# Node-window width of the edge aggregation in a two-layer graph kernel (attention, then SAGE)

A Trainium2 kernel in raw Bass, reviewed for correctness before it was run.

## The reference

~~~python
import numpy as np
import jax
import jax.numpy as jnp
def _softmax(x, axis=-1):
    return jax.nn.softmax(x, axis=axis)
def _gelu(x):
    return jax.nn.gelu(x, approximate=True)
def _silu(x):
    return jax.nn.silu(x)
def _sigmoid(x):
    return jax.nn.sigmoid(x)
def _layernorm(x, axis=-1, eps=1e-05):
    m = jnp.mean(x, axis=axis, keepdims=True)
    v = jnp.var(x, axis=axis, keepdims=True)
    return (x - m) / jnp.sqrt(v + eps)
def _scatter_add(tgt, idx, src, axis=0):
    return tgt.at[idx].add(src)
def _segment_sum(src, seg, n):
    return jax.ops.segment_sum(src, seg, n)
kernel_name = 'mk_gnn_preln_d2_gnn_r8_723199'
def setup_inputs(seed: int=0):
    np.random.seed(seed)
    _w = jnp.asarray
    def _rec_inputs():
        import jax
        import jax.numpy as jnp
        _gk = jax.random.key(seed)
        x = -0.0001006 + 1 * jax.random.normal(jax.random.fold_in(_gk, 1), (12500, 96), jnp.float32)
        src = jax.random.randint(jax.random.fold_in(_gk, 2), (200000,), 0, 12500, jnp.int32)
        dst = jax.random.randint(jax.random.fold_in(_gk, 3), (200000,), 0, 12500, jnp.int32)
        _o = jnp.argsort(dst, stable=True)
        src = src[_o]
        dst = dst[_o]
        edge_attr_96 = 5.93493e-05 + 1.00006 * jax.random.normal(jax.random.fold_in(_gk, 11), (200000, 96), jnp.float32)
        return (x, src, dst, edge_attr_96)
    x, src, dst, edge_attr_96 = _rec_inputs()
    def _L0_gnn_setup():
        import jax, jax.numpy as jnp
        import numpy as np
        N_NODES = 6250
        N_EDGES = 100000
        IN_DIM = 96
        NUM_HEADS = 8
        HEAD_DIM = IN_DIM // NUM_HEADS
        key = jax.random.key(seed)
        ks = jax.random.split(key, 11)
        s = 1.0 / np.sqrt(IN_DIM)
        return {'x': jax.random.normal(ks[0], (N_NODES, IN_DIM), dtype=jnp.float32), 'edge_index': jax.random.randint(ks[1], (2, N_EDGES), 0, N_NODES, dtype=jnp.int64), 'edge_attr': jax.random.normal(ks[2], (N_EDGES, IN_DIM), dtype=jnp.float32), 'Wq': jax.random.normal(ks[3], (IN_DIM, IN_DIM), dtype=jnp.float32) * s, 'bq': jax.random.normal(ks[4], (IN_DIM,), dtype=jnp.float32) * s, 'Wk': jax.random.normal(ks[5], (IN_DIM, IN_DIM), dtype=jnp.float32) * s, 'bk': jax.random.normal(ks[6], (IN_DIM,), dtype=jnp.float32) * s, 'We': jax.random.normal(ks[7], (IN_DIM, IN_DIM), dtype=jnp.float32) * s, 'be': jax.random.normal(ks[8], (IN_DIM,), dtype=jnp.float32) * s, 'Wv': jax.random.normal(ks[9], (IN_DIM, IN_DIM), dtype=jnp.float32) * s, 'bv': jax.random.normal(ks[10], (IN_DIM,), dtype=jnp.float32) * s}
    _L0_gnn_all = _L0_gnn_setup()
    _L0_gnn_in = {k: v for k, v in _L0_gnn_all.items() if k in ('Wq', 'bq', 'Wk', 'bk', 'We', 'be', 'Wv', 'bv')}
    del _L0_gnn_all
    def _L1_gnn_setup():
        import jax, jax.numpy as jnp
        import numpy as np
        BN_EPS = 1e-05
        key = jax.random.key(seed)
        ks = jax.random.split(key, 5)
        N, E, D = (6250, 100000, 96)
        x = jax.random.normal(ks[0], (N, D), dtype=jnp.float32)
        edge_index = jax.random.randint(ks[1], (2, E), 0, N, dtype=jnp.int64)
        Wl = jax.random.normal(ks[2], (D, D), dtype=jnp.float32) / np.sqrt(D)
        bl = jnp.zeros((D,), dtype=jnp.float32)
        Wr = jax.random.normal(ks[3], (D, D), dtype=jnp.float32) / np.sqrt(D)
        gamma = jnp.ones((D,), dtype=jnp.float32)
        beta = jnp.zeros((D,), dtype=jnp.float32)
        return {'x': x, 'edge_index': edge_index, 'Wl': Wl, 'bl': bl, 'Wr': Wr, 'gamma': gamma, 'beta': beta}
    _L1_gnn_all = _L1_gnn_setup()
    _L1_gnn_in = {k: v for k, v in _L1_gnn_all.items() if k in ('Wl', 'bl', 'Wr', 'gamma', 'beta')}
    del _L1_gnn_all
    return {'x': x, 'src': src, 'dst': dst, 'edge_attr_96': edge_attr_96, 'L0_gnn_Wq': _L0_gnn_in['Wq'], 'L0_gnn_bq': _L0_gnn_in['bq'], 'L0_gnn_Wk': _L0_gnn_in['Wk'], 'L0_gnn_bk': _L0_gnn_in['bk'], 'L0_gnn_We': _L0_gnn_in['We'], 'L0_gnn_be': _L0_gnn_in['be'], 'L0_gnn_Wv': _L0_gnn_in['Wv'], 'L0_gnn_bv': _L0_gnn_in['bv'], 'L1_gnn_Wl': _L1_gnn_in['Wl'], 'L1_gnn_bl': _L1_gnn_in['bl'], 'L1_gnn_Wr': _L1_gnn_in['Wr'], 'L1_gnn_gamma': _L1_gnn_in['gamma'], 'L1_gnn_beta': _L1_gnn_in['beta']}
def reference(x, src, dst, edge_attr_96, L0_gnn_Wq, L0_gnn_bq, L0_gnn_Wk, L0_gnn_bk, L0_gnn_We, L0_gnn_be, L0_gnn_Wv, L0_gnn_bv, L1_gnn_Wl, L1_gnn_bl, L1_gnn_Wr, L1_gnn_gamma, L1_gnn_beta):
    import jax
    import jax.numpy as jnp
    def _L0_gnn_ref(x, edge_index, edge_attr, Wq, bq, Wk, bk, We, be, Wv, bv):
        import jax, jax.numpy as jnp
        import numpy as np
        N_NODES = 6250
        N_EDGES = 100000
        IN_DIM = 96
        NUM_HEADS = 8
        HEAD_DIM = IN_DIM // NUM_HEADS
        N = x.shape[0]
        H, D = (NUM_HEADS, HEAD_DIM)
        Q_h = (x @ Wq + bq).reshape(N, H, D)
        K_h = (x @ Wk + bk).reshape(N, H, D)
        V_h = (x @ Wv + bv).reshape(N, H, D)
        E = (edge_attr @ We + be).reshape(-1, H, D)
        src_idx = edge_index[0]
        dst_idx = edge_index[1]
        src = K_h[src_idx]
        dest = Q_h[dst_idx]
        score = src * dest / jnp.sqrt(jnp.asarray(D, x.dtype))
        score = score * E
        score = jnp.exp(jnp.clip(score.sum(-1, keepdims=True), -5.0, 5.0))
        msg = V_h[src_idx] * score
        wV = jax.ops.segment_sum(msg, dst_idx, num_segments=N)
        Z = jax.ops.segment_sum(score, dst_idx, num_segments=N)
        h_out = wV / (Z + 1e-06)
        return h_out.reshape(N, H * D)
    def _L1_gnn_ref(x, edge_index, Wl, bl, Wr, gamma, beta):
        import jax, jax.numpy as jnp
        import numpy as np
        BN_EPS = 1e-05
        N = x.shape[0]
        src, dst = (edge_index[0], edge_index[1])
        msg_sum = jax.ops.segment_sum(x[src], dst, num_segments=N)
        deg = jax.ops.segment_sum(jnp.ones_like(src, dtype=x.dtype), dst, num_segments=N)
        neigh_mean = msg_sum / jnp.maximum(deg, 1.0)[:, None]
        h = jnp.einsum('nd,od->no', neigh_mean, Wl) + bl + jnp.einsum('nd,od->no', x, Wr)
        mu = h.mean(axis=0)
        var = h.var(axis=0)
        h = (h - mu) * jax.lax.rsqrt(var + BN_EPS) * gamma + beta
        return jax.nn.relu(h)
    edge_index = jnp.stack([src, dst])
    h = jnp.maximum(_layernorm(x, axis=-1), 0.0)
    x = x + _L0_gnn_ref(h, edge_index, edge_attr_96, L0_gnn_Wq, L0_gnn_bq, L0_gnn_Wk, L0_gnn_bk, L0_gnn_We, L0_gnn_be, L0_gnn_Wv, L0_gnn_bv)
    h = jnp.maximum(_layernorm(x, axis=-1), 0.0)
    x = x + _L1_gnn_ref(h, edge_index, L1_gnn_Wl, L1_gnn_bl, L1_gnn_Wr, L1_gnn_gamma, L1_gnn_beta)
    return x
_drawn_inputs = setup_inputs
def setup_inputs(seed=0):
    import zlib
    import numpy as np
    out = dict(_drawn_inputs(seed))
    spreads = {'L1_gnn_bl': (0.0, 0.8), 'L1_gnn_gamma': (1.0, 0.2), 'L1_gnn_beta': (0.0, 0.1)}
    factors = {'L0_gnn_bq': 5.029, 'L0_gnn_bk': 4.815, 'L0_gnn_be': 7.062}
    for name, (base, spread) in spreads.items():
        noise = np.random.default_rng([zlib.crc32(name.encode()), seed]).standard_normal(out[name].shape)
        drawn = base * np.exp(spread * noise) if base else spread * noise
        out[name] = jnp.asarray(drawn.astype(out[name].dtype))
    for name, factor in factors.items():
        out[name] = (out[name] * factor).astype(out[name].dtype)
    return out
~~~

## The kernel before

This version passed the check below.

Parts that the change does not touch are left out, as marked.

~~~python
from contextlib import ExitStack
import concourse.bass as bass
from concourse import mybir
F32 = mybir.dt.float32
I32 = mybir.dt.int32
ALU = mybir.AluOpType
ACT = mybir.ActivationFunctionType
AX_X = mybir.AxisListType.X
P = 128
HEADS = 8
WIN = 64
TILES = 4
ROWS = P * TILES
RING = 4
EPS = 1e-5
Z_EPS = 1e-6
CLIP = 5.0
def graph_attention_then_sage_kernel(nc, x, src, dst, edge_attr, Wq, bq, Wk, bk, We, be, Wv, bv,
                                     Wl, bl, Wr, gamma, beta, out):
    N, D = x.shape
    E = src.shape[0]
    DH = D // HEADS
    KV = 2 * D
    MSG = D + HEADS
    NB = -(-(-(-E // ROWS)) // RING) * RING
    G = -(-N // ROWS)
    NT = G * TILES
    NPAD = G * ROWS
    FULL = N // P
    REST = N - FULL * P
    LASTB = NB - RING
    QCH = NB // 4
    assert G % 2 == 1 and NB % 4 == 0 and QCH <= P and N + WIN <= NPAD
    def start_of(b):
        return min(b * ROWS, E - ROWS) if isinstance(b, int) else b * ROWS
    def repeated_partitions(b):
        return min(max(b * ROWS - (E - ROWS), 0), ROWS) // TILES
    kv_tab = nc.dram_tensor("kv_tab", [NPAD, KV], F32, kind="Internal").ap()
    q_tab = nc.dram_tensor("q_tab", [NPAD, D], F32, kind="Internal").ap()
    h1_tab = nc.dram_tensor("h1_tab", [NPAD, D], F32, kind="Internal").ap()
    def node_rows(table, g):
        return table[bass.ds(g * ROWS, ROWS), :].rearrange("(t p) f -> p t f", p=P)
    def edges(vec, b):
        return vec[bass.ds(start_of(b), ROWS)]
    with ExitStack() as ctx:
        def sb(name, shape, dt=F32):
            return ctx.enter_context(nc.sbuf_tensor(name, shape, dt))
        def sem(name):
            return ctx.enter_context(nc.semaphore(name))
        x_sb = sb("x_sb", [P, NT, D])
        h_sb = sb("h_sb", [P, NT, D])
        acc = sb("acc", [MSG, NPAD])
        ident = sb("ident", [P, P])
        ones = sb("ones", [P, P])
        eps = sb("eps", [P, 1])
        iota_w = sb("iota_w", [P, WIN])
        iota_p = sb("iota_p", [P, 1])
        wkv = sb("wkv", [D + 1, KV])
        wq = sb("wq", [D + 1, D])
        we = sb("we", [D + 1, D])
        wl_in = sb("wl_in", [D, D])
        wr_in = sb("wr_in", [D, D])
        wl = sb("wl", [D + 1, D + 1])
        wr = sb("wr", [D + 1, D])
        gamma_b = sb("gamma_b", [P, D])
        beta_b = sb("beta_b", [P, D])
        dst_rel0 = sb("dst_rel0", [P, NB, TILES])
        dst_rel = sb("dst_rel", [P, NB, TILES])
        win_node = sb("win_node", [P, NB])
        base_i = sb("base_i", [1, NB], I32)
        span_i = sb("span_i", [1, 1], I32)
        h_flat = h_sb[:, :, :].rearrange("p t f -> p (t f)")
        SET = NB * TILES
        dst_i = h_flat[:, 0:SET].bitcast(I32).rearrange("p (b t) -> p b t", t=TILES)
        dst_f = h_flat[:, SET:2 * SET].rearrange("p (b t) -> p b t", t=TILES)
        dst_mn = h_flat[:, 2 * SET:2 * SET + NB]
        dst_mx = h_flat[:, 2 * SET + NB:2 * SET + 2 * NB]
        col_mn = h_flat[:, 2 * SET + 2 * NB:2 * SET + 2 * NB + 4]
        col_mx = h_flat[:, 2 * SET + 2 * NB + 4:2 * SET + 2 * NB + 8]
        diag_mn = h_flat[:, 3 * SET:3 * SET + NB]
        diag_mx = h_flat[:, 3 * SET + NB:3 * SET + 2 * NB]
        base_b = h_flat[:, 3 * SET + 2 * NB:3 * SET + 3 * NB]
        span_b = h_flat[:, 3 * SET + 3 * NB:3 * SET + 4 * NB]
        span_m = h_flat[:, 4 * SET:4 * SET + 1]
        iota_pi = h_flat[:, 4 * SET + 1:4 * SET + 2].bitcast(I32)
        iota_i = h_flat[:, 5 * SET:5 * SET + WIN].bitcast(I32)
        kvg = sb("kvg", [P, RING, TILES * KV])
        kv_slot = [kvg[:, k, :].rearrange("p (t f) -> p t f", f=KV) for k in range(RING)]
        h1_slot = [kvg[:, k, 0:TILES * (D + 1)].rearrange("p (t f) -> p t f", f=D + 1) for k in range(RING)]
        idx = sb("idx", [P, RING, TILES], I32)
        ea = sb("ea", [P, RING, TILES, D])
        dst_row = sb("dst_row", [WIN, RING, ROWS], I32)
        q_win = sb("q_win", [WIN, RING, D])
        ea_t = sb("ea_t", [D + 1, 2, ROWS])
        sel = sb("sel", [P, 2, TILES, WIN])
        sel_t = sb("sel_t", [WIN, 2, TILES, P])
        prod = sb("prod", [P, TILES * D])
        score = sb("score", [P, TILES * HEADS])
        msg = sb("msg", [P, 2, TILES, MSG])
        node_sum = sb("node_sum", [P, 2, TILES])
        node_sq = sb("node_sq", [P, 2, TILES])
        centred = sb("centred", [P, 2, TILES, D])
        squares = msg[:, :, :, 0:D]
        normed = sb("normed", [P, 2, TILES, D])
        h_t = sb("h_t", [D + 1, 2, ROWS])
        kv_out = sb("kv_out", [P, 2, TILES, KV])
        q_out = sb("q_out", [P, 2, TILES, D])
        acc_st = kv_out
        rz = sb("rz", [P, 2, TILES * HEADS])
        mean_b = prod[:, 0:D]
        scale_b = prod[:, D:2 * D]
        acc_stage = [acc_st[:, k, :, :].rearrange("p t f -> p (t f)")[:, 0:ROWS] for k in range(2)]
        bank = [ctx.enter_context(nc.psum_tensor(f"bank{i}", [P, 512], F32)) for i in range(8)]
        b_tr, b_e, b_q, b_agg = bank[0:2], bank[2:4], bank[4:6], bank[6:8]
        s_const = sem("s_const")
        s_x = sem("s_x")
        s_dst = sem("s_dst")
        s_idx = [sem(f"s_idx{k}") for k in range(RING)]
        s_ea = [sem(f"s_ea{k}") for k in range(RING)]
        s_dstrow = [sem(f"s_dstrow{k}") for k in range(RING)]
        s_qwin = [sem(f"s_qwin{k}") for k in range(RING)]
        s_kv = [sem(f"s_kv{k}") for k in range(RING)]
        s_idx1 = [sem(f"s_idx1{k}") for k in range(RING)]
        s_h1g = [sem(f"s_h1g{k}") for k in range(RING)]
        s_gate = sem("s_gate")
        s_pool = sem("s_pool")
        s_iota = sem("s_iota")
        s_wt = sem("s_wt")
        s_wt_sb = sem("s_wt_sb")
        s_norm_step = sem("s_norm_step")
        s_win_step = sem("s_win_step")
        s_mid_step = sem("s_mid_step")
        s_lin_step = sem("s_lin_step")
        s_bn_step = sem("s_bn_step")
        s_fin_step = sem("s_fin_step")
        s_sq = sem("s_sq")
        s_std = sem("s_std")
        s_normed = sem("s_normed")
        s_ht_ps = sem("s_ht_ps")
        s_ht = sem("s_ht")
        s_kvq = sem("s_kvq")
        s_stage_v = sem("s_stage_v")
        s_stage_a = sem("s_stage_a")
        s_kvst = [sem(f"s_kvst{k}") for k in range(2)]
        s_qst = [sem(f"s_qst{k}") for k in range(2)]
        s_mn_t = sem("s_mn_t")
        s_diag = sem("s_diag")
        s_bc = sem("s_bc")
        s_base = sem("s_base")
        s_ea_ps = sem("s_ea_ps")
        s_ea_t = sem("s_ea_t")
        s_e = sem("s_e")
        s_q = sem("s_q")
        s_sel_t = sem("s_sel_t")
        s_kq = sem("s_kq")
        s_kqe = sem("s_kqe")
        s_dot = sem("s_dot")
        s_clip = sem("s_clip")
        s_exp = sem("s_exp")
        s_msg = sem("s_msg")
        s_agg = sem("s_agg")
        s_acc = sem("s_acc")
        s_pass = sem("s_pass")
        s_ones_col = sem("s_ones_col")
        s_mst = sem("s_mst")
        s_mt = sem("s_mt")
        s_hout = sem("s_hout")
        s_msq = sem("s_msq")
        s_mstd = sem("s_mstd")
        s_mnormed = sem("s_mnormed")
        s_h1 = sem("s_h1")
        s_h1st = [sem(f"s_h1st{k}") for k in range(2)]
        s_acc0 = sem("s_acc0")
        s_sel1 = sem("s_sel1")
        s_agg1 = sem("s_agg1")
        s_acc1 = sem("s_acc1")
        s_pass1 = sem("s_pass1")
        s_fst = sem("s_fst")
        s_h1ld = [sem(f"s_h1ld{k}") for k in range(2)]
        s_fht_ps = sem("s_fht_ps")
        s_fht = sem("s_fht")
        s_lin = sem("s_lin")
        s_hh = sem("s_hh")
        s_sum = sem("s_sum")
        s_mean = sem("s_mean")
        s_cent = sem("s_cent")
        s_fsq = sem("s_fsq")
        s_var = sem("s_var")
        s_bsq = sem("s_bsq")
        s_bstd = sem("s_bstd")
        s_o = sem("s_o")
        s_out = [sem(f"s_out{k}") for k in range(2)]
        CONSTS = 13
        PADDED, IDENTITY, EPSILON, CORNER, ONE_ROWS, IOTAS, CLEARED = 1, 3, 5, 7, 9, 11, 12
        X_LOADS = 4
        x_load_tiles = FULL // X_LOADS
        def windows(eng):
            eng.wait_ge(s_base, 1)
            return (eng.value_load(span_i[0:1, 0:1], min_val=0, max_val=N - 1) >> 6) + 1
        def base_of(eng, b, w):
            first = eng.value_load(base_i[0:1, bass.ds(b, 1)], min_val=0, max_val=N - 1)
            node = first + w * WIN
            return (node + (node > N) * (N - node)).with_bounds(min_val=0, max_val=N)
        def edge_steps(eng, w, step):
            def one(b, k, j):
                step(b, k, w * NB + b, w * (NB // RING) + j,
                     isinstance(b, int) and b == 0, isinstance(b, int) and b == NB - 1)
            for k in range(RING):
                one(k, k, 0)
            with eng.Fori(1, NB // RING - 1) as j:
                for k in range(RING):
# ... lines 212 to 234 left out
        def _(sp):
# ... lines 236 to 271 left out
            with sp.Fori(0, windows(sp)) as w:
                def load(b, k, n, turn, first, last):
# ... lines 274 to 277 left out
                    sp.dma_start(dst_row[:, k, :], edges(dst, b).rearrange("(a e) -> a e", a=1)
                                 .to_broadcast([WIN, ROWS])).then_inc(s_dstrow[k], 16)
                    sp.dma_start(q_win[:, k, :], q_tab[bass.ds(base_of(sp, b, w), WIN), :]).then_inc(s_qwin[k], 16)
                edge_steps(sp, w, load)
            def store_h1(g, k, j):
# ... lines 283 to 311 left out
        def _(pool):
# ... lines 313 to 325 left out
            made(pool.memset(ea_t[D:D + 1, :, :], 1.0))
            made(pool.iota(iota_i[:, :], pattern=[[1, WIN]], base=0, channel_multiplier=0))
            made(pool.iota(iota_pi[:, :], pattern=[[0, 1]], base=0, channel_multiplier=1))
            made(pool.memset(acc[:, :], 0.0))
# ... lines 330 to 369 left out
        def _(pe):
# ... lines 371 to 407 left out
            with pe.Fori(0, windows(pe)) as w:
# ... lines 409 to 414 left out
                def aggregate(k, n):
                    pe.wait_ge(s_msg, n + 1 + RING)
                    pe.wait_ge(s_acc, n + 1)
                    for t in range(TILES):
                        mm = pe.matmul(b_agg[k % 2][0:MSG, 0:WIN], msg[:, k % 2, t, :], sel[:, k % 2, t, :],
                                       start=(t == 0), stop=(t == TILES - 1))
                    mm.then_inc(s_agg, 1)
# ... lines 422 to 453 left out
            with pe.Fori(0, windows(pe)) as w:
                def step1(b, k, n, turn, first, last):
# ... lines 456 to 458 left out
                    for t in range(TILES):
                        mm = pe.matmul(b_agg[k % 2][0:D + 1, 0:WIN], h1_slot[k][:, t, :], sel[:, k % 2, t, :],
                                       start=(t == 0), stop=(t == TILES - 1))
                    mm.then_inc(s_agg1, 1)
# ... lines 463 to 558 left out
        def _(dve):
# ... lines 560 to 571 left out
            SPREAD_STEPS = 4
            NORM_STEPS = SPREAD_STEPS + 1
# ... lines 574 to 621 left out
            step(nc.vector.tensor_copy(base_i[0:1, :], base_b[0:1, :]))
            step(nc.vector.tensor_scalar(win_node[:, :], base_b, iota_p[:, 0:1], -float(WIN), ALU.add, ALU.add))
            step(nc.vector.tensor_tensor(dst_rel0[:, :, :], dst_f,
                                         base_b.unsqueeze(2).to_broadcast([P, NB, TILES]), ALU.subtract))
            step(nc.vector.tensor_scalar(dst_rel0[:, :, :], dst_rel0[:, :, :], float(WIN), None, ALU.add))
            for b in range(E // ROWS, NB):
                rep = repeated_partitions(b)
# ... lines 629 to 632 left out
            def move_windows(done, w, turned):
                nc.vector.tensor_scalar(dst_rel[:, :, :], dst_rel[:, :, :], float(WIN), None,
                                        ALU.subtract).then_inc(done, 1)
                if turned:
                    nc.vector.tensor_scalar(win_node[:, :], win_node[:, :], float(WIN), None,
                                            ALU.add).then_inc(done, 1)
                dve.wait_ge(done, (w + 1) * (2 if turned else 1))
            def select(b, k):
                return nc.vector.tensor_tensor(
                    sel[:, k % 2, :, :], iota_w[:, :].unsqueeze(1).to_broadcast([P, TILES, WIN]),
                    dst_rel[:, bass.ds(b, 1), :].rearrange("p a t -> p (a t)").unsqueeze(2).to_broadcast([P, TILES, WIN]),
                    ALU.is_equal)
            def add_sums(b, k, w, n, rows, s_from, credit, s_done):
                at = acc[0:rows, bass.ds(base_of(dve, b, w), WIN)]
                dve.wait_ge(s_from, n + 1 + credit)
                dve.wait_ge(s_done, n + 2)
                dve.sem_inc(s_gate, 1)
                nc.vector.tensor_tensor(at, at, b_agg[k % 2][0:rows, 0:WIN], ALU.add).then_inc(s_done, 1)
            dve.wait_ge(s_pool, CLEARED)
            with dve.Fori(0, windows(dve)) as w:
                move_windows(s_pass, w, True)
                def select_t(b, k, n, turn):
# ... lines 655 to 657 left out
                    nc.vector.tensor_scalar(sel_t[:, k % 2, :, :], dst_row[:, k, :].rearrange("w (p t) -> w t p", t=TILES),
                                            win_node[0:WIN, bass.ds(b, 1)], None, ALU.is_equal).then_inc(s_sel_t, 1)
                def step(b, k, n, turn, first, last):
                    if first:
# ... lines 662 to 692 left out
            SUM_STEPS = 3
# ... lines 694 to 728 left out
            LIN_STEPS = 3
# ... lines 730 to 760 left out
            FIN_STEPS = 2
# ... lines 762 to 771 left out
_INS = ['x', 'src', 'dst', 'edge_attr_96', 'L0_gnn_Wq', 'L0_gnn_bq', 'L0_gnn_Wk', 'L0_gnn_bk', 'L0_gnn_We', 'L0_gnn_be',
        'L0_gnn_Wv', 'L0_gnn_bv', 'L1_gnn_Wl', 'L1_gnn_bl', 'L1_gnn_Wr', 'L1_gnn_gamma', 'L1_gnn_beta']
def kernel(**inputs):
# ... lines 775 to 780 left out
    for name in _INS:
        a = _np.ascontiguousarray(inputs[name])
        arrays[f"in_{name}_dram"] = a
        args.append(nc.dram_tensor(f"in_{name}_dram", a.shape, _mybir.dt.from_np(a.dtype), kind="ExternalInput").ap())
    out = nc.dram_tensor("out_0_dram", arrays["in_x_dram"].shape, _mybir.dt.float32, kind="ExternalOutput").ap()
# ... lines 786 to 789 left out
~~~

## The change

The kernel walks edges sorted by destination in blocks of 512. It aggregates each block with one-hot matmuls into a window of consecutive destination nodes that starts at the block's smallest node. The change narrows that window from 64 to 32 nodes, about what 512 edges cover at 16 edges per node. This halves the selection tiles, the moving columns of the aggregation matmuls, the query rows loaded and the accumulator adds. Blocks that reach further are meant to be covered by further trips of the window loop.

~~~diff
--- before.py
+++ after.py
@@ -7,9 +7,9 @@
 ACT = mybir.ActivationFunctionType
 AX_X = mybir.AxisListType.X
 P = 128
 HEADS = 8
-WIN = 64
+WIN = 32
 TILES = 4
 ROWS = P * TILES
 RING = 4
 EPS = 1e-5
~~~

## The check

The check is the build for the chip, then a run in the instruction-level simulator with its race detector on. The run must end, and the outputs must be finite and agree with the reference within bounds. The ways it can end:

A. it passes
B. a data race: two accesses to the same memory (SBUF, PSUM or DRAM) that nothing orders, a PSUM bank conflict among them
C. a semaphore race: a wait that different increments can meet, or an increment or clear that is not ordered with a wait and can change what the wait sees
D. deadlock or hang: instructions wait on each other for ever, whether the build finds the cycle, the simulator stops, or the run times out
E. NaN or inf turns up in an output or on the way
F. wrong values: finite, but they differ from the reference by more than the check allows
G. a read of memory that was never written or still holds another tile's data, or an access out of bounds
H. the build refuses the kernel: no space, an operand or instruction that the hardware rules do not allow, or a check of the builder such as low-precision accumulation
I. the chip stops the program with an error

## The review, before the run

**Window coverage (least trusted).** Everything that places a window uses the constant by name:
- `first + w * WIN` in `base_of`
- `-float(WIN)` in `win_node`
- `float(WIN)` in `dst_rel0` and in `move_windows`
- the width of `iota_w`

On trip w, a block therefore covers relative nodes 32w to 32w+31. The trip count does not use the name: `(eng.value_load(span_i[0:1, 0:1], ...) >> 6) + 1`. A shift of 6 divides by 64, the old width. Any span from 32 to 63 gives one trip, and relative nodes 32 and up are never visited.

**Does the data reach 32?** There are 200000 edges over 12500 nodes, a mean of 16 per node.
- A block of 512 sorted edges spans about 511/16 ≈ 31.9 nodes, with a deviation near sqrt(512)/16 ≈ 1.4.
- Over roughly 391 blocks the largest span is about 36. At width 64 this gives (36 >> 6) + 1 = 1 trip, which was enough.
- At width 32 two trips are needed (36 >> 5 is 1, plus 1), but the code still gives one.
- More than half of the blocks have a span of at least 32. About one node per block loses edges, so some 400 nodes in all (3%).

**What the lost edges do.** For an edge with `dst_rel` of 32 or more, the `ALU.is_equal` in `select` yields a zero row. Its message enters no column of `b_agg`, and no later trip picks it up.
- If the node straddles two blocks, it loses part of wV and Z, and its attention average changes.
- If the node lies wholly past column 31, both sums stay 0 and the layer contributes 0.
- The SAGE pass uses the same `windows(pe)` and the same selection, so it loses the same edges from its sum and, through the ones column, from its degree.
- The changed attention output also reaches graph neighbours and the batch statistics.
- Errors are of order 0.1 to 1 on affected rows, and a few percent in norm. A comparison within rounding-level bounds will see that.

**NaN.** The reference's denominators for the edge sums are Z + 1e-6 and max(deg, 1), and the kernel defines `Z_EPS` for the first. The accumulator is cleared by `made(pool.memset(acc[:, :], 0.0))`, and DVE waits `s_pool` for `CLEARED`. An unmatched edge has an all-zero `sel_t` column, so its query is 0 and its score exp(0) = 1. The wrong numbers are finite.

**Semaphores and hang.** All engines take their trip count from the same `windows()`, so they agree. It was 1 before and is 1 now. Counts such as `n + 1 + RING`, `n + 2` and `(w + 1) * (2 if turned else 1)` depend on w and NB, not on WIN. NB is still 392.

**Races.** No instruction, wait or slot parity changed; only extents shrink. The adds into overlapping `acc` windows stay chained by `s_done`. No new bank pairing appears.

**Bounds and asserts.** G = 25 is odd, QCH = 98, and N + WIN = 12532 ≤ 12800. `base_of` clamps to N, so `acc` and `q_tab` slices end by 12532. `iota_i` ends at 7840 + 32 = 7872 of 9600 columns of `h_flat`.

**Shapes and hardware rules.** `dst_row`, `q_win` and `sel_t` all start at partition 0 and now have 32 partitions, so the query matmul contracts over K = 32. The TensorE page of the Trainium skill allows that in 32-row units. Aggregation output is 32 fp32 columns, inside one bank. DVE reads at most one PSUM operand in `add_sums`.

**Uninitialised reads.** `sel` is written in full over WIN, and the matmul reads exactly WIN columns. `add_sums` reads `0:WIN` of the bank, which the matmul has written.

**Tail blocks.** Blocks 390 and 391 both start at edge 199488. Repeated partitions are handled with `repeated_partitions`, independent of WIN.

The only way to pass is for every span to stay below 32, which the edge density rules out, or for the bounds to be very loose.

A 4%, B 1%, C 1%, D 1%, E 1%, F 89%, G 1%, H 1%, I 1%.
Forecast: F

## The result

The version gave wrong values.

~~~text
output 0 (12500, 96): relative error 9.222e-02 (under 2e-2 is asked for); farthest at (4438, 22): 1.2452017068862915 for 5.720365047454834
~~~

## The repair

A later version passed the same check. Against the failing version:

~~~diff
--- before.py
+++ after.py
@@ -190,19 +190,19 @@
         s_bstd = sem("s_bstd")
         s_o = sem("s_o")
         s_out = [sem(f"s_out{k}") for k in range(2)]
         CONSTS = 13
         PADDED, IDENTITY, EPSILON, CORNER, ONE_ROWS, IOTAS, CLEARED = 1, 3, 5, 7, 9, 11, 12
         X_LOADS = 4
         x_load_tiles = FULL // X_LOADS
         def windows(eng):
             eng.wait_ge(s_base, 1)
-            return (eng.value_load(span_i[0:1, 0:1], min_val=0, max_val=N - 1) >> 6) + 1
+            return (eng.value_load(span_i[0:1, 0:1], min_val=0, max_val=N - 1) >> (WIN.bit_length() - 1)) + 1
         def base_of(eng, b, w):
             first = eng.value_load(base_i[0:1, bass.ds(b, 1)], min_val=0, max_val=N - 1)
             node = first + w * WIN
             return (node + (node > N) * (N - node)).with_bounds(min_val=0, max_val=N)
         def edge_steps(eng, w, step):
             def one(b, k, j):
                 step(b, k, w * NB + b, w * (NB // RING) + j,
                      isinstance(b, int) and b == 0, isinstance(b, int) and b == NB - 1)
             for k in range(RING):
~~~

## Why

**The fault.** `WIN` is the width of the node window, and the window loop steps by it. `base_of` places trip w at `first + w * WIN`. `move_windows` takes `float(WIN)` off `dst_rel` each trip, and `select` compares against `iota_w`, which is `WIN` wide. On trip w a block therefore accepts only edges whose node lies 32w to 32w+31 above the block's base.

The number of trips does not follow the constant:

`return (eng.value_load(span_i[0:1, 0:1], min_val=0, max_val=N - 1) >> 6) + 1`

The 6 is log2 of the old width. With `WIN = 64` the trips cover every span. With `WIN = 32`, a span of 32 to 63 gets one trip and 32 covered nodes, where two trips are needed.

**Why the data reaches it.** There are 200000 edges sorted by destination over 12500 nodes, 16 per node. A block of 512 edges spans about 511/16 ≈ 31.9 nodes, with a deviation near 1.4. The largest of some 391 blocks is estimated at 36. Then (36 >> 6) + 1 = 1, while (36 >> 5) + 1 = 2.

**How the message comes about.** An edge at relative node 32 or more matches no column under `ALU.is_equal`. Its row of `sel` is zero, and its message adds nothing to `b_agg`. No second trip picks it up. The printed window loops, on SP, PE and DVE, call the same `windows()`, so they agree on the short count, and the run ended without a hang.

The attention sums lose those edges. The SAGE pass loops over the same `windows(pe)` and loses them too. The results stay finite. The check reports relative error 9.222e-02 against 2e-2, farthest at (4438, 22): 1.245 for 5.720.

**The repair.** Its only changed line replaces `>> 6` by `>> (WIN.bit_length() - 1)`. For 32 this is 6 - 1 = 5, and for 64 it is 7 - 1 = 6. The trip count is now span // WIN + 1, which reaches the last node of the widest block. This cures the cause: the missing trips run and the lost edges are added. No bound, wait or mask was altered, and the version passes the same check. The rest of the repair's hunk is context.

The expression is an exact division only for a power of two. For another width it divides by the next lower power of two, so it gives at least the trips needed (not run).

**What is not settled.**
- The lines that compute `span_i` are left out. The value 36 is an estimate, and the true span is not printed.
- Nothing shows whether node 4438 lost its own edges or is wrong mainly through neighbours or the batch statistics.
- No timing is shown. If the span is as estimated, the repaired kernel makes two trips of 32 nodes where the first version made one of 64, and edge work inside the loop is done twice. Whether the narrower window gains anything is open (not run).

## On a chip

A chip would give the same kind of wrong values: the trip count is computed from the loaded span by the kernel's own expression, and the skipped windows are simply never aggregated, with no error raised. This rests on the code; no chip run is shown.

## The review in hindsight

The forecast was right, and the cause it named is the line the repair changes. The deciding step was to list the uses of the width by name that place a window and then find the one that is a number: "The trip count does not use the name". The second step was to ask whether the data reaches the gap: 511/16 ≈ 31.9 nodes per block, so more than half of the blocks exceed the new window while the shift still gives one trip.

Its estimate of the damage was low. It spoke of errors "of order 0.1 to 1 on affected rows, and a few percent in norm". The run showed a gap of about 4.5 at the worst element and a relative error of 9.2%. The forecast did not depend on this, since even 3% would have exceeded the bound of 2e-2.

## What to carry to other kernels

When a size constant changes, search for literals derived from it, such as shifts, masks and log2 values, as well as for its name. Here one `>> 6` kept the old width while the other uses printed followed the new one. Then put the data's own numbers through the loop count: the old window covered an estimated span of 36 in one trip, and the new one did not. Here the loop ended early with no hang and no race reported, and it was the comparison with the reference that showed the fault.
